# GpSimd accumulate-DMA path for the softmax denominators: the instructions issued ahead of each gather

A Trainium2 kernel in raw Bass, reviewed for correctness before it was run.

## The reference

~~~python
import numpy as np
import jax
import jax.numpy as jnp
def _softmax(x, axis=-1):
    return jax.nn.softmax(x, axis=axis)
def _gelu(x):
    return jax.nn.gelu(x, approximate=True)
def _silu(x):
    return jax.nn.silu(x)
def _sigmoid(x):
    return jax.nn.sigmoid(x)
def _layernorm(x, axis=-1, eps=1e-05):
    m = jnp.mean(x, axis=axis, keepdims=True)
    v = jnp.var(x, axis=axis, keepdims=True)
    return (x - m) / jnp.sqrt(v + eps)
def _scatter_add(tgt, idx, src, axis=0):
    return tgt.at[idx].add(src)
def _segment_sum(src, seg, n):
    return jax.ops.segment_sum(src, seg, n)
kernel_name = 'mk_seq_postln_d1_jaxref_r4_151869'
def setup_inputs(seed: int=0):
    np.random.seed(seed)
    _w = jnp.asarray
    def _L0_attn_setup():
        import jax, jax.numpy as jnp
        import numpy as np
        D = 512
        HQ = 16
        HKV = 4
        HEAD_DIM = D // HQ
        REP = HQ // HKV
        key = jax.random.key(seed)
        kx, kq, kk, kv, ko = jax.random.split(key, 5)
        B, S = (2, 512)
        scale = 1.0 / np.sqrt(D)
        return {'x': jax.random.normal(kx, (B, S, D), dtype=jnp.float32), 'Wq': jax.random.normal(kq, (D, HQ * HEAD_DIM), dtype=jnp.float32) * scale, 'Wk': jax.random.normal(kk, (D, HKV * HEAD_DIM), dtype=jnp.float32) * scale, 'Wv': jax.random.normal(kv, (D, HKV * HEAD_DIM), dtype=jnp.float32) * scale, 'Wo': jax.random.normal(ko, (D, D), dtype=jnp.float32) * scale}
    _L0_attn_in = _L0_attn_setup()
    def _L0_ffn_setup():
        import jax, jax.numpy as jnp
        import numpy as np
        QMAX = 127.0
        QMIN = -128.0
        key = jax.random.key(seed)
        k1, k2, k3 = jax.random.split(key, 3)
        B, N, D, O = (4, 1024, 512, 512)
        x = jax.random.normal(k1, (B, N, D), dtype=jnp.float32)
        weight = jax.random.normal(k2, (O, D), dtype=jnp.float32)
        bias = jax.random.normal(k3, (O,), dtype=jnp.float32)
        return {'x': x, 'weight': weight, 'bias': bias}
    _L0_ffn_in = _L0_ffn_setup()
    _d = {'L0_attn_x': _L0_attn_in['x'], 'L0_attn_Wq': _L0_attn_in['Wq'], 'L0_attn_Wk': _L0_attn_in['Wk'], 'L0_attn_Wv': _L0_attn_in['Wv'], 'L0_attn_Wo': _L0_attn_in['Wo'], 'L0_ffn_weight': _L0_ffn_in['weight'], 'L0_ffn_bias': _L0_ffn_in['bias']}
    _x0 = _d['L0_attn_x']
    _d['L0_attn_x'] = jax.random.normal(jax.random.fold_in(jax.random.key(seed), 1), (8, 512, 512), dtype=_x0.dtype)
    del _x0
    return _d
def reference(L0_attn_x, L0_attn_Wq, L0_attn_Wk, L0_attn_Wv, L0_attn_Wo, L0_ffn_weight, L0_ffn_bias):
    def _L0_attn_ref(x, Wq, Wk, Wv, Wo):
        import jax, jax.numpy as jnp
        import numpy as np
        D = 512
        HQ = 16
        HKV = 4
        HEAD_DIM = D // HQ
        REP = HQ // HKV
        B, S, _ = x.shape
        q = (x @ Wq).reshape(B, S, HQ, HEAD_DIM).transpose(0, 2, 1, 3)
        k = (x @ Wk).reshape(B, S, HKV, HEAD_DIM).transpose(0, 2, 1, 3)
        v = (x @ Wv).reshape(B, S, HKV, HEAD_DIM).transpose(0, 2, 1, 3)
        k = jnp.repeat(k, REP, axis=1)
        v = jnp.repeat(v, REP, axis=1)
        scores = jnp.einsum('bhqd,bhkd->bhqk', q, k) / jnp.sqrt(jnp.asarray(HEAD_DIM, dtype=x.dtype))
        attn = jax.nn.softmax(scores, axis=-1)
        out = jnp.einsum('bhqk,bhkd->bhqd', attn, v)
        out = out.transpose(0, 2, 1, 3).reshape(B, S, HQ * HEAD_DIM)
        return out @ Wo
    def _L0_ffn_ref(x, weight, bias):
        import jax, jax.numpy as jnp
        import numpy as np
        QMAX = 127.0
        QMIN = -128.0
        w_max = jnp.clip(jnp.max(jnp.abs(weight), axis=1, keepdims=True), 1e-08, None)
        w_scale = w_max / QMAX
        w_q = jnp.clip(jnp.round(weight / w_scale), QMIN, QMAX).astype(jnp.int8)
        w_scale = w_scale.squeeze(1).astype(jnp.float32)
        x_max = jnp.max(jnp.abs(x), axis=2, keepdims=True)
        x_scale = jnp.maximum(x_max / QMAX, 1e-12)
        x_q = jnp.clip(jnp.round(x / x_scale), QMIN, QMAX).astype(jnp.int8)
        acc = jnp.einsum('bnd,od->bno', x_q.astype(jnp.int32), w_q.astype(jnp.int32))
        y = acc.astype(jnp.float32) * x_scale.astype(jnp.float32) * w_scale[None, None, :]
        y = y + bias
        return y.astype(x.dtype)
    x = L0_attn_x
    x = _layernorm(x + _L0_attn_ref(x, L0_attn_Wq, L0_attn_Wk, L0_attn_Wv, L0_attn_Wo), axis=-1)
    x = _layernorm(x + _L0_ffn_ref(x, L0_ffn_weight, L0_ffn_bias), axis=-1)
    return x
_drawn_inputs = setup_inputs
def setup_inputs(seed=0):
    import zlib
    import numpy as np
    out = dict(_drawn_inputs(seed))
    spreads = {}
    factors = {}
    for name, (base, spread) in spreads.items():
        noise = np.random.default_rng([zlib.crc32(name.encode()), seed]).standard_normal(out[name].shape)
        drawn = base * np.exp(spread * noise) if base else spread * noise
        out[name] = jnp.asarray(drawn.astype(out[name].dtype))
    for name, factor in factors.items():
        out[name] = (out[name] * factor).astype(out[name].dtype)
    return out
~~~

## The kernel before

This version passed the check below.

Parts that the change does not touch are left out, as marked.

~~~python
from contextlib import ExitStack
import concourse.bass as bass
from concourse import mybir
F32 = mybir.dt.float32
F32R = mybir.dt.float32r
BF16 = mybir.dt.bfloat16
ALU = mybir.AluOpType
ACT = mybir.ActivationFunctionType
AX_X = mybir.AxisListType.X
P = 128
HEAD = 32
NKV = 4
LN_EPS = 1e-5
QMAX = 127.0
QMIN = -128.0
FREE = 1
ROUND = 12582912.0
K, Q0, V, VT, Q1, Q2, Q3 = 4, 5, 6, 7, 8, 9, 10
FRONT = 11
SPLIT_AT = {0: 0, 1: 1, 2: 2, 3: 3, K: 4, Q0: 5, Q1: 6, Q2: 7, Q3: 8}
SPLITS = 9
Q_JOB = (Q0, Q1, Q2, Q3)
LEAD = 24
FIRST_LEAD = 16
FIRST_Q2_AFTER = (1, 5, 7, 9)
PV_AT = 1
MIDDLE = dict(
# ... lines 28 to 44 left out
    res1_dve=(16, 28, 40, 51),
    stats1_dve=(18, 29, 41, 52),
    rstd1_pool=(19, 30, 43, 54),
    norm1_act=(19, 31, 43, 54),
    maxx_dve=(21, 32, 43, 55),
    round_act=(21, 33, 45, 57),
    xq_pe=(23, 35, 46, 58),
    xq_act=(23, 35, 46, 58),
    add_bias_dve=(22, 35, 45, 57),
    ffn_pe=(24, 36, 47, 60),
    rescale_dve=(24, 36, 47, 60),
    res2_dve=(24, 36, 48, 61),
    stats2_dve=(25, 36, 48, 62),
    rstd2_pool=(26, 36, 52, 63),
    norm2_act=(29, 44, 52, 63))
FIRST = dict(
    front_pe={Q3: (0, 1, 2, 3), 0: (6,), 1: (10,), 2: (12,), 3: (16,), K: (18, 19, 20), Q0: (23, 25), V: (29, 31,
        32), VT: (34,), Q1: (37, 39, 40), Q2: (43, 44, 47, 48)},
    front_act={Q3: 3, 0: 7, 1: 10, 2: 12, 3: 15, K: 20, Q0: 26, V: 32, VT: 34, Q1: 39, Q2: 49},
    front_dve={Q3: 4, 0: 9, 1: 11, 2: 13, 3: 16, K: 21, Q0: 27, Q1: 41, Q2: 49},
    sums_pe=(14, 22, 35, 51),
    inv_act=(15, 22, 35, 50),
    correct_dve=(19, 23, 37, 53),
    scale_dve=(21, 26, 44, 56),
    norm_dve=(22, 32, 46, 59),
    o_act=(1, 17, 34, 49),
    max_pe=(9, 25, 40, 56),
    max_hi_act=(9, 25, 39, 56),
    max_lo_dve=(10, 27, 39, 57))
LAST = dict(
    front_pe={Q3: (0, 1)},
    front_act={Q3: 2},
    front_dve={Q3: 4},
    sums_pe=(7, 22, 38, 55),
    inv_act=(7, 22, 39, 55),
    correct_dve=(9, 23, 42, 56),
    scale_dve=(9, 27, 42, 60),
    norm_dve=(9, 31, 42, 60),
    o_act=(3, 18, 36, 49),
    max_pe=(10, 25, 44, 60),
    max_hi_act=(10, 27, 44, 54),
    max_lo_dve=(10, 27, 44, 51),
    o_hi_act=(10, 20, 32, 40),
    o_lo_dve=(12, 22, 36, 47),
    wo_pe=((13, 14, 16), (26, 27, 28), (39, 40), (50, 51, 52)),
    load_sp=(18, 24, 42, 50),
    res1_dve=(16, 28, 41, 52),
    stats1_dve=(17, 29, 41, 52),
    rstd1_pool=(18, 31, 42, 55),
    norm1_act=(20, 32, 43, 55),
    maxx_dve=(20, 32, 43, 57),
    round_act=(21, 33, 45, 57),
    xq_pe=(22, 35, 46, 59),
    xq_act=(22, 35, 46, 59),
    add_bias_dve=(22, 34, 47, 57),
    ffn_pe=(24, 36, 47, 61),
    rescale_dve=(24, 36, 48, 61),
    res2_dve=(25, 37, 49, 62),
    stats2_dve=(26, 37, 55, 62),
    rstd2_pool=(29, 42, 57, 62),
    norm2_act=(29, 43, 57, 63))
def plan_of(front, tail):
    return MIDDLE if front and tail else FIRST if front else LAST
WO_HI_ACT = (6, 8, 10, 13)
WO_LO_DVE = (9, 11, 12, 14)
PREPARE_DVE = 15
SPREAD_SCALES = 23
WEIGHT_T_PE = (26, 34, 42, 47)
LAST_HI_ACT = (37, 44, 60)
LAST_LO_DVE = (39, 47, 61)
LAST_WO_PE = (47, 57, 58)
LAST_STEPS = dict(res1=0, rstd1=0, norm1=4, bias=5, maxx=6, round=7, xqt=8, xq=9, ffn=10, rescale=12, res2=14,
                  rstd2=15, norm2=15)
LAST_TILE = 2
LAST_TAIL = [(step, t) for _, t, step in sorted((at + t * LAST_TILE, t, step) for t in range(4) for step, at in LAST_STEPS.items())]
def attention_ffn_kernel(nc, x, wq, wk, wv, wo, w_ffn, bias_ffn, out):
    B, S, D = x.shape
    KC = D // P
    QT = S // P
    GROUPS = D // (NKV * HEAD)
    STEPS = GROUPS * QT
    UNITS = STEPS * NKV
    SCALE = float(HEAD) ** -0.5
    STACK = 3 * HEAD
    STACK_M = STACK + 2
    STACKED = 16 * 3 * NKV
    GATHERED = 16 * (QT - 2)
    PASSES = 3 * KC
    assert (D, S, GROUPS, QT, KC) == (512, 512, 4, 4, 4) and B % 2 == 0
    with ExitStack() as ctx:
        def sb(name, shape, dt=F32):
            return ctx.enter_context(nc.sbuf_tensor(name, shape, dt))
        def bank(name, n=1):
            return ctx.enter_context(nc.psum_tensor(name, [P, n, 512], F32))
        def sem(name):
            return ctx.enter_context(nc.semaphore(name))
        ident = sb("ident", [P, P])
        ones = sb("ones", [P, P])
        wq_hi, wq_lo = (sb(f"wq_{h}", [P, KC, GROUPS, P], F32R) for h in ("hi", "lo"))
        wkv_hi, wkv_lo = (sb(f"wkv_{h}", [P, KC, 2, P], F32R) for h in ("hi", "lo"))
        wo_hi, wo_lo = (sb(f"wo_{h}", [P, GROUPS, D], F32R) for h in ("hi", "lo"))
        w_int = sb("w_int", [P, KC, D], BF16)
        w_scale = sb("w_scale", [P, D])
        bias = sb("bias", [P, D])
        w_stat = sb("w_stat", [P, 3, KC])
        x_tok = sb("x_tok", [P, QT, D])
        x_hi, x_lo = (sb(f"x_{h}", [P, KC, S], F32R) for h in ("hi", "lo"))
        q_parts = sb("q_parts", [P, 2, S])
        k_parts = sb("k_parts", [P, 2, S])
        q_stack = sb("q_stack", [P, GROUPS, NKV, S], F32R)
        k_stack = sb("k_stack", [P, 2, NKV, S], F32R)
        v_tok = sb("v_tok", [P, 2, QT, P])
        row_max = sb("row_max", [P, 2, NKV * QT])
        neg_max = sb("neg_max", [NKV * QT, 2, P])
        probs = sb("probs", [P, QT, NKV, S])
        prob_sum = sb("prob_sum", [P, NKV, S])
        inv_sum = sb("inv_sum", [P, S])
        one_ish = sb("one_ish", [P, S])
        o_norm = sb("o_norm", [P, 2, GROUPS, S])
        o_hi, o_lo = (sb(f"o_{h}", [P, GROUPS, P], F32R) for h in ("hi", "lo"))
        stats = sb("stats", [P, QT, 6])
        mv1, mv2 = sb("mv1", [P, QT, 2]), sb("mv2", [P, QT, 2])
        rs1, rs2 = sb("rs1", [P, QT, 4]), sb("rs2", [P, QT, 4])
        small = sb("small", [P, 3])
        stack_mark = sb("stack_mark", [P, 3])
        freed_mark = sb("freed_mark", [P, 6])
        x_scale = sb("x_scale", [P, QT, 3])
        s_bank, st_bank = bank("s_bank", 2), bank("st_bank", 2)
        o_bank, z_bank, front_bank, tail_bank = (bank(n)[:, 0, :] for n in ("o_bank", "z_bank", "front_bank", "tail_bank"))
        y_sb, xn_sb, z_sb, u_sb = (sb(n, [P, D]) for n in ("y_sb", "xn_sb", "z_sb", "u_sb"))
        xq_sb = sb("xq_sb", [P, KC, P], BF16)
        one_set = dict(y=y_sb[:], xn=xn_sb[:], z=z_sb[:], u=u_sb[:], xq=xq_sb[:], bank=tail_bank)
        last_sets = [dict(y=x_tok[:, t, :], xn=probs[:, 0, t, :], z=probs[:, 1, t, :], u=probs[:, 2, t, :],
                          xq=probs[:, 3, t, 0:D // 2].bitcast(BF16).rearrange("p (c t) -> p c t", c=KC),
                          bank=(front_bank, s_bank[:, 0, :], s_bank[:, 1, :], tail_bank)[t]) for t in range(QT)]
        first_bank = {0: front_bank, 1: tail_bank, 2: s_bank[:, 0, :], 3: s_bank[:, 1, :], K: st_bank[:, 0, :],
                      Q0: st_bank[:, 1, :], V: o_bank, VT: front_bank, Q1: tail_bank, Q2: o_bank}
        first_parts = {V: probs[:, 2, 0:1, :], Q1: probs[:, 2, 1:3, :], Q2: probs[:, 3, 0:2, :]}
        wq_raw, wkv_raw, wo_raw, wf_raw = probs[:, 0], probs[:, 1], o_norm[:, 0], o_norm[:, 1]
        consts_set, ident_set = sem("consts_set"), sem("ident_set")
        wq_in, wo_in, wf_in, bias_in = (sem(n) for n in ("wq_in", "wo_in", "wf_in", "bias_in"))
        wkv_in = (sem("wk_in"), sem("wv_in"))
        wkv_hi_done, wkv_lo_done, wq_hi_done, wq_lo_done = (sem(n) for n in ("wkv_hi_done", "wkv_lo_done", "wq_hi_done", "wq_lo_done"))
        wo_hi_done, wo_lo_done = sem("wo_hi_done"), sem("wo_lo_done")
        w_max_done, w_stat_done, w_diag_done, w_bcast = (sem(n) for n in ("w_max_done", "w_stat_done", "w_diag_done", "w_bcast"))
        w_rounded, w_clipped, w_t_done, w_t_read = (sem(n) for n in ("w_rounded", "w_clipped", "w_t_done", "w_t_read"))
        x_tok_in = [sem(f"x_tok_in{n}") for n in range(QT)]
        front_done, front_hi, front_lo = sem("front_done"), sem("front_hi"), sem("front_lo")
        q_stacked = [sem(f"q_stacked{i}") for i in range(GROUPS)]
        k_stacked = sem("k_stacked")
        first_k_stacked = [sem(f"first_k_stacked{j}") for j in range(NKV)]
        first_q_stacked = [sem(f"first_q_stacked{j}") for j in range(NKV)]
        first_q2_stacked = sem("first_q2_stacked")
        s_done, max_done = sem("s_done"), sem("max_done")
        mt_done, mh_done, ml_done = sem("mt_done"), sem("mh_done"), sem("ml_done")
        m_stacked = [sem(f"m_stacked{i}") for i in range(GROUPS)]
        st_done, exp_done, pv_done, o_read = sem("st_done"), sem("exp_done"), sem("pv_done"), sem("o_read")
        pair_done, gathered = sem("pair_done"), sem("gathered")
        z_done, ln_done, inv_done = sem("z_done"), sem("ln_done"), sem("inv_done")
        correct_done, scaled_done, norm_done = sem("correct_done"), sem("scaled_done"), sem("norm_done")
        o_hi_done, o_lo_done, wo_done = sem("o_hi_done"), sem("o_lo_done"), sem("wo_done")
        last_hi_done, last_lo_done = sem("last_hi_done"), sem("last_lo_done")
        x_res_in, y_done, mv1_done, mv2_done = (sem(n) for n in ("x_res_in", "y_done", "mv1_done", "mv2_done"))
        rs1_done, rs2_done = sem("rs1_done"), sem("rs2_done")
        xn_done, xmax_done, xsc_done, xinv_done = sem("xn_done"), sem("xmax_done"), sem("xsc_done"), sem("xinv_done")
        xb_done, round_done, xqt_done, xqt_read = sem("xb_done"), sem("round_done"), sem("xqt_done"), sem("xqt_read")
        ffn_done, u_done, z2_done = (sem(n) for n in ("ffn_done", "u_done", "z2_done"))
        out_done, out_stored = sem("out_done"), sem("out_stored")
        def wait(eng, s, value):
            if not (isinstance(value, int) and value <= 0):
                eng.wait_ge(s, value)
        def leads_of(b, p, u):
            if isinstance(b, int) and b == 0 and u < LEAD - FIRST_LEAD:
                places = (FIRST_LEAD + 2 * u, FIRST_LEAD + 2 * u + 1)
            elif is_last(b) and u + LEAD >= UNITS:
                places = ()
            else:
                places = (u + LEAD,)
            for place in places:
                over, n = divmod(place, UNITS)
                yield b + over, (p + over) % 2, n // (QT * NKV), n // QT % NKV, n % QT
        def before(b, p, i):
            return (b, p, i - 1) if i else (b - 1, 1 - p, GROUPS - 1)
        def buffers(b, t):
            return last_sets[t] if isinstance(b, int) and b == B - 1 else one_set
        def is_last(b):
            return isinstance(b, int) and b == B - 1
        def stack_heads(eng, heads, dst, parts, done):
            for j in heads:
                for r, part in enumerate(parts):
                    eng.dma_start(dst[r * HEAD:(r + 1) * HEAD, j, :].bitcast(F32),
                                  part[j * HEAD:(j + 1) * HEAD, :]).then_inc(done, 16)
        def first_stack_k(eng, j):
            eng.wait_ge(front_lo, SPLIT_AT[K] + 1)
            hi, lo = k_parts[:, 0, :], k_parts[:, 1, :]
            stack_heads(eng, (j,), k_stack[:, 0, :, :], (hi, lo, hi), first_k_stacked[j])
        def first_stack_q(eng, j):
            eng.wait_ge(front_lo, SPLIT_AT[Q0] + 1)
            hi, lo = q_parts[:, 0, :], q_parts[:, 1, :]
            stack_heads(eng, (j,), q_stack[:, 0, :, :], (hi, hi, lo), first_q_stacked[j])
        block = ctx.enter_context(nc.Block())
        @block.tensor
        def _(pe):
            def share(part, parts):
                return range(PASSES * part // parts, PASSES * (part + 1) // parts)
            def passes(dst, a_hi, a_lo, b_hi, b_lo, numbers):
                for n in numbers:
                    c, m = divmod(n, 3)
                    left, right = ((a_hi, b_hi), (a_hi, b_lo), (a_lo, b_hi))[m]
                    last = nc.tensor.matmul(dst, left(c), right(c), start=(n == 0), stop=(n == PASSES - 1))
                return last
            def front_job(b, f, to, v_parts, numbers=range(PASSES)):
                if f < K:
                    pe.wait_ge(x_tok_in[f], b * 16 + 16)
                    for c in range(KC):
                        last = nc.tensor.transpose(to[:, c * P:(c + 1) * P], x_tok[:, f, c * P:(c + 1) * P], ident[:])
                elif f == VT:
                    for t in range(QT):
                        last = nc.tensor.transpose(to[:, t * P:(t + 1) * P], v_parts[:, 0, t * P:(t + 1) * P], ident[:])
                else:
                    if f in (K, V):
                        n = int(f == V)
                        w_hi, w_lo = (lambda c: wkv_hi[:, c, n, :]), (lambda c: wkv_lo[:, c, n, :])
                    else:
                        n = Q_JOB.index(f)
                        w_hi, w_lo = (lambda c: wq_hi[:, c, n, :]), (lambda c: wq_lo[:, c, n, :])
                    last = passes(to, w_hi, w_lo, lambda c: x_hi[:, c, :], lambda c: x_lo[:, c, :], numbers)
                if numbers.stop == PASSES:
                    last.then_inc(front_done, 1)
            def front_in_turn(b, f, part, parts):
                if part == 0:
                    if f in (VT, Q1):
                        wait(pe, front_hi, b * FRONT + f)
                    else:
                        wait(pe, front_lo, b * SPLITS + (SPLIT_AT[Q0] + 1 if f == V else SPLIT_AT[f]))
                    if isinstance(b, int) and b == 0:
                        pe.wait_ge(wq_lo_done, GROUPS)
                front_job(b, f, front_bank, k_parts, share(part, parts) if f >= K and f != VT else range(PASSES))
            def scores(b, p, i, j, qt):
                if qt == 0 and isinstance(b, int) and b == 0 and i == 0:
                    pe.wait_ge(first_k_stacked[j], STACKED // NKV)
                    pe.wait_ge(first_q_stacked[j], STACKED // NKV)
                elif qt == 0:
                    pe.wait_ge(q_stacked[i], (b + 1) * STACKED)
                    if i == 0 and j == 0:
                        pe.wait_ge(k_stacked, (b + 1) * STACKED)
                wait(pe, max_done, b * UNITS + (i * NKV + j) * QT + qt - 1)
                nc.tensor.matmul(s_bank[:, qt % 2, :], q_stack[0:STACK, i, j, qt * P:(qt + 1) * P],
                                 k_stack[0:STACK, p, j, :], start=True, stop=True).then_inc(s_done, 1)
            def scores_t(b, p, u):
                i, kt, j = u // (QT * NKV), u // NKV % QT, u % NKV
# ... lines 296 to 619 left out
        def _(dve):
# ... lines 621 to 673 left out
            def residual1(b, t):
# ... lines 675 to 679 left out
                dve.wait_ge(wo_done, FREE + n + 1)
                nc.vector.tensor_tensor(w["y"], w["bank"], w["y"], ALU.add).then_inc(y_done, 1)
            def statistics(t, source, mv, done):
                nc.vector.bn_stats(stats[:, t, :], source)
# ... lines 684 to 698 left out
            def add_bias(b, t):
                w, n = buffers(b, t), b * QT + t
                dve.wait_ge(xn_done, n + 1)
                if not is_last(b):
                    dve.wait_ge(out_done, FREE + n)
                nc.vector.tensor_tensor(w["z"], w["xn"], bias[:], ALU.add).then_inc(xb_done, 1)
            def rescale(b, t):
                w, n = buffers(b, t), b * QT + t
# ... lines 707 to 711 left out
            def residual2(b, t):
                w, n = buffers(b, t), b * QT + t
                dve.wait_ge(u_done, FREE + n + 1)
                dve.wait_ge(xb_done, FREE + n + 1)
                nc.vector.tensor_tensor(w["z"], w["u"], w["z"], ALU.add).then_inc(z2_done, 1)
            def statistics2(b, t):
                dve.wait_ge(z2_done, b * QT + t + 1)
                statistics(t, buffers(b, t)["z"], mv2, mv2_done)
            def prepare_ffn_weight(n):
                if n < KC:
                    if n == 0:
                        dve.wait_ge(wf_in, 16)
                        dve.wait_ge(bias_in, 16)
                    nc.vector.tensor_reduce(w_stat[:, 0, n:n + 1], wf_raw[:, n, :], AX_X, ALU.max,
                                            apply_absolute_value=True).then_inc(w_max_done, 1)
                elif n == KC:
                    dve.wait_ge(w_max_done, KC)
                    nc.vector.tensor_scalar(w_stat[:, 1, :], w_stat[:, 0, :], 1e-8, 1.0 / QMAX, ALU.max,
                                            ALU.mult).then_inc(w_stat_done, 1)
                    dve.wait_ge(w_stat_done, 1)
                    nc.vector.reciprocal(w_stat[:, 2, :], w_stat[:, 1, :]).then_inc(w_stat_done, 1)
                elif n == KC + 1:
                    dve.wait_ge(w_stat_done, 2)
                    for o in range(KC):
                        nc.vector.tensor_scalar(xn_sb[:, o * P:(o + 1) * P], ident[:], w_stat[:, 1, o:o + 1], None,
                                                ALU.mult).then_inc(w_diag_done, 1)
                elif n < 2 * KC + 2:
                    o = n - KC - 2
                    nc.vector.tensor_scalar(wf_raw[:, o, :], wf_raw[:, o, :], w_stat[:, 2, o:o + 1], ROUND, ALU.mult,
                                            ALU.add).then_inc(w_rounded, 1)
                    dve.wait_ge(w_rounded, o + 1)
                    nc.vector.tensor_scalar(wf_raw[:, o, :], wf_raw[:, o, :], ROUND + QMAX, ROUND + QMIN, ALU.min,
                                            ALU.max).then_inc(w_clipped, 1)
            def segment(b, p, front, tail):
                plan = plan_of(front, tail)
                for u in range(UNITS):
                    for lead in leads_of(b, p, u):
                        row_maxima(*lead)
                    if u in plan["max_lo_dve"]:
                        i = plan["max_lo_dve"].index(u) + 1
                        if i < GROUPS or front:
                            max_lo(b + i // GROUPS, i % GROUPS)
                    for i in range(GROUPS):
                        gb, gp, gi = before(b, p, i)
                        if (i or tail) and u == plan["correct_dve"][i]:
                            correct(gb, gi)
                        if (i or tail) and u == plan["scale_dve"][i]:
                            scale_o(gb, gp, gi)
                        if (i or tail) and u == plan["norm_dve"][i]:
                            normalize(gb, gp, gi)
                    for f, unit in plan["front_dve"].items():
                        if u == unit and (front or f == Q3):
                            front_part(b if f == Q3 else b + 1, f, front_bank, k_parts if f == K else q_parts)
                    for t in range(QT):
                        if tail and u == plan["o_lo_dve"][t]:
                            o_split_lo(b - 1, 1 - p, t)
                        if tail and u == plan["res1_dve"][t]:
                            residual1(b - 1, t)
                        if tail and u == plan["stats1_dve"][t]:
                            statistics1(b - 1, t)
                        if tail and u == plan["maxx_dve"][t]:
                            scale_of_x(b - 1, t)
                        if tail and u == plan["add_bias_dve"][t]:
                            add_bias(b - 1, t)
                        if tail and u == plan["rescale_dve"][t]:
                            rescale(b - 1, t)
                        if tail and u == plan["res2_dve"][t]:
                            residual2(b - 1, t)
                        if tail and u == plan["stats2_dve"][t]:
                            statistics2(b - 1, t)
                        if not tail and u == WO_LO_DVE[t]:
                            dve.wait_ge(wo_hi_done, t + 1)
                            nc.vector.tensor_tensor(wo_lo[:, t, :], wo_raw[:, t, :], wo_hi[:, t, :].bitcast(F32),
                                                    ALU.subtract).then_inc(wo_lo_done, 1)
                        if not front and t < QT - 1 and u == LAST_LO_DVE[t]:
                            last_split_lo(t)
                    if not tail and u >= PREPARE_DVE:
                        prepare_ffn_weight(u - PREPARE_DVE)
            for n, value in enumerate((-0.5, LN_EPS, -1.0)):
                last = nc.vector.memset(small[:, n:n + 1], value)
            last.then_inc(consts_set, 1)
            nc.vector.memset(ones[:], 1.0).then_inc(consts_set, 1)
            for n, freed in enumerate((u_done, wo_done, xb_done, out_done, out_stored, xqt_done)):
                nc.vector.memset(freed_mark[:, n:n + 1], 0.0).then_inc(freed, FREE)
            nc.vector.memset(k_stack[STACK:P, :, :, :].bitcast(F32), 1.0).then_inc(consts_set, 1)
            first_front(0)
            first_front(1)
            wkv_part(0)
            first_front(2)
            first_front(3)
            wq_part(0)
            first_front(K)
            wkv_part(1)
            first_front(Q0)
            wq_part(1)
            wq_part(2)
            wq_part(3)
            first_front(Q1)
            for n in range(FIRST_LEAD):
                row_maxima(0, 0, 0, n // QT, n % QT)
                if n == FIRST_Q2_AFTER[-1] + 1:
                    first_front(Q2)
            max_lo(0, 0)
            segment(0, 0, front=True, tail=False)
            with dve.Fori(1, B - 2, 2) as b:
                segment(b, 1, front=True, tail=True)
                segment(b + 1, 0, front=True, tail=True)
            segment(B - 1, 1, front=False, tail=True)
            correct(B - 1, GROUPS - 1)
            scale_o(B - 1, 1, GROUPS - 1)
            normalize(B - 1, 1, GROUPS - 1)
            last_split_lo(GROUPS - 1)
            for step, t in LAST_TAIL:
                if step == "res1":
                    residual1(B - 1, t)
                    statistics1(B - 1, t)
                if step == "maxx":
                    scale_of_x(B - 1, t)
                if step == "rescale":
                    rescale(B - 1, t)
                if step == "res2":
                    residual2(B - 1, t)
                    statistics2(B - 1, t)
        @block.gpsimd
        def _(pool):
            def add_probs(b, s, j):
                i, kt = divmod(s, QT)
                wait(pool, z_done, b * GROUPS + i)
                pool.wait_ge(exp_done, b * UNITS + s * NKV + j + 1)
                nc.gpsimd.tensor_tensor(prob_sum[:, j, :], probs[:, 0, j, :], probs[:, kt, j, :], ALU.add).then_inc(pair_done, 1)
            def gather_probs(b, s):
                i, kt = divmod(s, QT)
                pool.wait_ge(consts_set, 3)
                if kt == 2:
                    pool.wait_ge(pair_done, (b * GROUPS + i + 1) * NKV)
                else:
                    pool.wait_ge(gathered, (b * GROUPS + i) * GATHERED + 16 * (kt - 2))
                pool.wait_ge(exp_done, b * UNITS + (s + 1) * NKV)
                pool.dma_start(prob_sum[:], probs[:, kt, :, :], accum_op=ALU.add).then_inc(gathered, 16)
            def inv_std(n, t, mv, mv_done, rs, done):
                pool.wait_ge(mv_done, n + 1)
                nc.gpsimd.tensor_tensor(rs[:, t, 3:4], mv[:, t, 0:1], small[:, 2:3], ALU.mult)
                nc.gpsimd.tensor_tensor(rs[:, t, 0:1], mv[:, t, 1:2], small[:, 1:2], ALU.add)
                pool.drain()
                nc.gpsimd.tensor_tensor(rs[:, t, 1:2], rs[:, t, 0:1], small[:, 0:1], ALU.pow)
                pool.drain()
                nc.gpsimd.tensor_tensor(rs[:, t, 2:3], rs[:, t, 3:4], rs[:, t, 1:2], ALU.mult).then_inc(done, 1)
            def segment(b, front, tail):
                plan = plan_of(front, tail)
                for u in range(UNITS):
                    s, j = divmod(u, NKV)
                    for t in range(QT):
                        if tail and u == plan["rstd1_pool"][t]:
                            inv_std((b - 1) * QT + t, t, mv1, mv1_done, rs1, rs1_done)
                        if tail and u == plan["rstd2_pool"][t]:
                            inv_std((b - 1) * QT + t, t, mv2, mv2_done, rs2, rs2_done)
                    pb, ps = (b, s - 1) if s else (b - 1, STEPS - 1)
                    if ps % QT == 1 and (s > 0 or tail):
                        add_probs(pb, ps, j)
                    if ps % QT > 1 and j == 0 and (s > 0 or tail) and (front or s == 0 or ps < STEPS - 2):
                        gather_probs(pb, ps)
            nc.gpsimd.memset(ident[:], 0.0).then_inc(ident_set, 1)
            pool.wait_ge(ident_set, 1)
            nc.gpsimd.affine_select(out=ident[:], in_=ident[:], compare_op=ALU.not_equal, fill=1.0, base=0,
                                    pattern=[[-1, P]], channel_multiplier=1).then_inc(ident_set, 1)
            pool.wait_ge(consts_set, 3)
            for j in range(NKV):
                pool.dma_start(wo_raw[j * HEAD:(j + 1) * HEAD, :, :],
                               wo[j * P:(j + 1) * P, :].rearrange("(i r) n -> r i n", i=GROUPS)).then_inc(wo_in, 16)
            first_stack_k(pool, 2)
            first_stack_k(pool, 3)
            first_stack_q(pool, 3)
            pool.wait_ge(front_lo, SPLIT_AT[Q2] + 1)
            hi, lo = first_parts[Q2][:, 0, :], first_parts[Q2][:, 1, :]
            stack_heads(pool, range(NKV), q_stack[:, 2, :, :], (hi, hi, lo), first_q2_stacked)
            pool.wait_ge(m_stacked[0], 32)
            pool.dma_start(wf_raw, w_ffn.rearrange("(o p) d -> p o d", p=P)).then_inc(wf_in, 16)
            pool.dma_start(bias[:], bias_ffn.rearrange("(a n) -> a n", a=1).to_broadcast([P, D])).then_inc(bias_in, 16)
            for j in range(NKV):
                pool.wait_ge(first_k_stacked[j], STACKED // NKV)
                pool.wait_ge(first_q_stacked[j], STACKED // NKV)
            nc.gpsimd.memset(stack_mark[:, 0:1], 0.0).then_inc(k_stacked, STACKED)
            nc.gpsimd.memset(stack_mark[:, 1:2], 0.0).then_inc(q_stacked[0], STACKED)
            pool.wait_ge(first_q2_stacked, STACKED)
            nc.gpsimd.memset(stack_mark[:, 2:3], 0.0).then_inc(q_stacked[2], STACKED)
            segment(0, front=True, tail=False)
            with pool.Fori(1, B - 2, 2) as b:
                segment(b, front=True, tail=True)
                segment(b + 1, front=True, tail=True)
            segment(B - 1, front=False, tail=True)
            for step, t in LAST_TAIL:
                n = (B - 1) * QT + t
                if step == "rstd1":
                    inv_std(n, t, mv1, mv1_done, rs1, rs1_done)
                if step == "bias":
                    w = last_sets[t]
                    pool.wait_ge(xn_done, n + 1)
                    nc.gpsimd.tensor_tensor(w["z"], w["xn"], bias[:], ALU.add).then_inc(xb_done, 1)
                if step == "rstd2":
                    inv_std(n, t, mv2, mv2_done, rs2, rs2_done)
        @block.sync
        def _(sp):
            def load_x(b, t):
                wait(sp, front_done, (b - 1) * FRONT + t + 1)
                sp.dma_start(x_tok[:, t, :], x[b, t * P:(t + 1) * P, :]).then_inc(x_tok_in[t], 16)
            def stack_front(b, p, f, parts):
                sp.wait_ge(front_lo, b * SPLITS + SPLIT_AT[f] + 1)
                hi, lo = parts[:, 0, :], parts[:, 1, :]
                if f == K:
                    stack_heads(sp, range(NKV), k_stack[:, p, :, :], (hi, lo, hi), k_stacked)
                else:
                    i = Q_JOB.index(f)
                    stack_heads(sp, range(NKV), q_stack[:, i, :, :], (hi, hi, lo), q_stacked[i])
            def stack_max(b, i):
                sp.wait_ge(ml_done, b * GROUPS + i + 1)
                for n in range(2):
                    sp.dma_start(q_stack[STACK + n:STACK + n + 1, i, :, :].bitcast(F32), neg_max[:, n, :]).then_inc(m_stacked[i], 16)
            def load_residual(b, t):
                sp.wait_ge(xqt_done, FREE + b * QT + t)
                sp.dma_start(y_sb[:], x[b, t * P:(t + 1) * P, :]).then_inc(x_res_in, 16)
            def store(b, t):
                sp.wait_ge(out_done, FREE + b * QT + t + 1)
                sp.dma_start(out[b, t * P:(t + 1) * P, :], buffers(b, t)["u"]).then_inc(out_stored, 16)
            def segment(b, p, front, tail):
                plan = plan_of(front, tail)
                for u in range(UNITS):
                    if u == 0:
                        for t in range(QT):
                            if front:
                                load_x(b + 1, t)
                            else:
                                sp.wait_ge(front_done, b * FRONT + t + 1)
                                sp.dma_start(x_tok[:, t, :], x[b, t * P:(t + 1) * P, :]).then_inc(x_tok_in[t], 16)
                    for t in range(QT):
                        if tail and u == plan["load_sp"][t]:
                            load_residual(b - 1, t)
                        if tail and u == plan["norm2_act"][t]:
                            store(b - 1, t)
                    if u in plan["max_lo_dve"]:
                        i = plan["max_lo_dve"].index(u) + 1
                        if i < GROUPS or front:
                            stack_max(b + i // GROUPS, i % GROUPS)
                    for f, unit in plan["front_dve"].items():
                        if f >= K and u == unit and (front or f == Q3):
                            stack_front(b if f == Q3 else b + 1, p if f == Q3 else 1 - p, f, k_parts if f == K else q_parts)
            load_x(0, 0)
            load_x(0, 1)
            sp.dma_start(wkv_raw[:, :, 0:P], wk.rearrange("(c p) n -> p c n", p=P)).then_inc(wkv_in[0], 16)
            load_x(0, 2)
            load_x(0, 3)
            sp.dma_start(wq_raw, wq.rearrange("(c p) n -> p c n", p=P)).then_inc(wq_in, 16)
            sp.dma_start(wkv_raw[:, :, P:2 * P], wv.rearrange("(c p) n -> p c n", p=P)).then_inc(wkv_in[1], 16)
            sp.wait_ge(consts_set, 3)
            first_stack_k(sp, 0)
            first_stack_k(sp, 1)
            first_stack_q(sp, 0)
            first_stack_q(sp, 1)
            first_stack_q(sp, 2)
            stack_front(0, 0, Q1, first_parts[Q1])
            stack_max(0, 0)
            segment(0, 0, front=True, tail=False)
            with sp.Fori(1, B - 2, 2) as b:
                segment(b, 1, front=True, tail=True)
                segment(b + 1, 0, front=True, tail=True)
# ... lines 976 to 979 left out
_INS = ["L0_attn_x", "L0_attn_Wq", "L0_attn_Wk", "L0_attn_Wv", "L0_attn_Wo", "L0_ffn_weight", "L0_ffn_bias"]
def kernel(**inputs):
# ... lines 982 to 987 left out
    for name in _INS:
        a = _np.ascontiguousarray(inputs[name])
        arrays[f"in_{name}"] = a
        args.append(nc.dram_tensor(f"in_{name}", a.shape, _mybir.dt.from_np(a.dtype), kind="ExternalInput").ap())
    shape = tuple(inputs["L0_attn_x"].shape)
    args.append(nc.dram_tensor("out_0", shape, _mybir.dt.float32, kind="ExternalOutput").ap())
# ... lines 994 to 997 left out
~~~

## The change

The softmax denominator is built on the GpSimd queue: `add_probs` sums the first two key tiles into `prob_sum`, then `gather_probs` adds the other two with accumulating DMAs. The change drops the repeated wait on `consts_set`, which the preamble has already met. In its place, after the real waits, it issues one tiny GpSimd add on constants into a new one-column scratch tensor, `gather_mark`. Each accumulating DMA is then preceded by a real engine instruction rather than by a spare wait, and the arithmetic of the kernel stays the same.

~~~diff
--- before.py
+++ after.py
@@ -166,8 +166,9 @@
         mv1, mv2 = sb("mv1", [P, QT, 2]), sb("mv2", [P, QT, 2])
         rs1, rs2 = sb("rs1", [P, QT, 4]), sb("rs2", [P, QT, 4])
         small = sb("small", [P, 3])
         stack_mark = sb("stack_mark", [P, 3])
+        gather_mark = sb("gather_mark", [P, 1])
         freed_mark = sb("freed_mark", [P, 6])
         x_scale = sb("x_scale", [P, QT, 3])
         s_bank, st_bank = bank("s_bank", 2), bank("st_bank", 2)
         o_bank, z_bank, front_bank, tail_bank = (bank(n)[:, 0, :] for n in ("o_bank", "z_bank", "front_bank", "tail_bank"))
@@ -840,14 +841,14 @@
                 pool.wait_ge(exp_done, b * UNITS + s * NKV + j + 1)
                 nc.gpsimd.tensor_tensor(prob_sum[:, j, :], probs[:, 0, j, :], probs[:, kt, j, :], ALU.add).then_inc(pair_done, 1)
             def gather_probs(b, s):
                 i, kt = divmod(s, QT)
-                pool.wait_ge(consts_set, 3)
                 if kt == 2:
                     pool.wait_ge(pair_done, (b * GROUPS + i + 1) * NKV)
                 else:
                     pool.wait_ge(gathered, (b * GROUPS + i) * GATHERED + 16 * (kt - 2))
                 pool.wait_ge(exp_done, b * UNITS + (s + 1) * NKV)
+                nc.gpsimd.tensor_tensor(gather_mark[:], small[:, 0:1], small[:, 0:1], ALU.add)
                 pool.dma_start(prob_sum[:], probs[:, kt, :, :], accum_op=ALU.add).then_inc(gathered, 16)
             def inv_std(n, t, mv, mv_done, rs, done):
                 pool.wait_ge(mv_done, n + 1)
                 nc.gpsimd.tensor_tensor(rs[:, t, 3:4], mv[:, t, 0:1], small[:, 2:3], ALU.mult)
~~~

## The check

The check is the build for the chip, then a run in the instruction-level simulator with its race detector on. The run must end, and the outputs must be finite and agree with the reference within bounds. The ways it can end:

A. it passes
B. a data race: two accesses to the same memory (SBUF, PSUM or DRAM) that nothing orders, a PSUM bank conflict among them
C. a semaphore race: a wait that different increments can meet, or an increment or clear that is not ordered with a wait and can change what the wait sees
D. deadlock or hang: instructions wait on each other for ever, whether the build finds the cycle, the simulator stops, or the run times out
E. NaN or inf turns up in an output or on the way
F. wrong values: finite, but they differ from the reference by more than the check allows
G. a read of memory that was never written or still holds another tile's data, or an access out of bounds
H. the build refuses the kernel: no space, an operand or instruction that the hardware rules do not allow, or a check of the builder such as low-precision accumulation
I. the chip stops the program with an error

## The review, before the run

**Removed wait.** `consts_set` gets three DVE increments: the last `small` memset, `ones`, and the `k_stack` memset. The GpSimd stream runs `pool.wait_ge(consts_set, 3)` before loading `wo_raw`, ahead of every `segment`. No line shown clears or lowers the semaphore, so the wait in `gather_probs` was already met on every trip. Removing it loses no edge.

**Reads of `small[:, 0:1]`.** DVE writes it once, in the preamble. The preamble wait orders that write before any GpSimd read. `inv_std` already reads the same column on the same queue with no further wait. The value is -0.5, so the sum is -1.0, finite and initialised.

**The DMA itself.**
- `prob_sum` is written by `add_probs`, and the kt=2 gather still waits `pair_done >= (b*GROUPS+i+1)*NKV`. That is four increments per group, one per head.
- The kt=3 gather still waits `gathered >= (b*GROUPS+i)*GATHERED + 16`. GATHERED is 32, two DMAs of 16 per group, so it waits for exactly the kt=2 DMA of its own group. The two read-modify-writes stay serial.
- `exp_done >= b*UNITS+(s+1)*NKV` still precedes the DMA. The new add sits between that wait and the DMA in one in-order stream, and the wait stays in program order before both.
- The add touches neither `prob_sum` nor `probs`.

**Semaphores.** The add has no `then_inc`. Counts of `gathered`, `pair_done` and `exp_done` are unchanged, as are the skipped gathers of the last segment (`ps < STEPS - 2`). No new wait exists, so no new cycle can form.

**Space.** The declared tensors come to about 212,528 bytes per partition before padding. The Trainium skill's SBUF page gives 224 KiB active less 16 KiB of descriptor scratch, about 208 KiB. About 300 bytes remain. `gather_mark` needs 4, or 32 to 64 if padded. Padding the other small tensors to 32 bytes adds about 80, so it still fits, but the margin is thin.

**Legality.** The instruction is a GpSimd `tensor_tensor` on `[P, 1]` fp32 SBUF operands with ALU.add, the same form as in `inv_std`. There is no PSUM operand and the start is 4-byte aligned.

**Least trusted place: repeated writes of `gather_mark[:]`.** Nothing reads it, so only write-after-write matters.
- From kt=3 of one group to kt=2 of the next there is a real edge. Four `add_probs` instructions follow on the same engine, and the kt=2 gather waits for their `pair_done`. In-order completion covers the earlier mark.
- From kt=2 to kt=3 within a group the link is weaker. The intervening wait is on `gathered`, raised by a DMA issued after the first mark, not by the mark itself. In segment 0 no `inv_std` drain falls between them.
- A detector that demands a completion edge even for two writes on one engine could object here. The separate columns of `stack_mark` and `freed_mark` show the author avoiding that pattern elsewhere.
- Against it, both writes come from one queue. The Trainium skill's GPSIMD page says each core serves its own 16 partitions and starts the next instruction after finishing its share. The TensorE page calls this queue strict FIFO per Q7. The second write therefore cannot land before the first on any partition.
- The hazard the kernel guards with `pool.drain()` in `inv_std` is a read after a write. No read of `gather_mark` exists.
- A GpSimd DMA wait of full DMA length also separates the two writes.

**Numerics.** No output depends on `gather_mark`. Results should match the earlier version, apart from slightly later gathers. Later gathers only delay consumers that wait on `gathered`.

Chances: A 62, B 26, C 2, D 2, E 1, F 1, G 1, H 4, I 1.

Forecast: A

## The result

The version failed with a data race.

~~~text
RaceCondition: Single-core race (core 0)
WRITE(gather_mark) without proper synchronization with prior op WRITE(gather_mark) which is Pool instruction #42, but this WRITE is only synchronized with Pool instructions through #41.
Prior Instruction I-6339 :  PL TensorTensor wait:S[exp_done]>=12 out=[dt.float32@gather_mark_set:[[1, 128], [1, 1]]] in=[dt.float32@small_set:[[3, 128], [1, 1]], dt.float32@small_set:[[3, 128], [1, 1]]] op=AluOpType.add 
Current Instruction I-6343 :  PL TensorTensor wait:S[exp_done]>=16 out=[dt.float32@gather_mark_set:[[1, 128], [1, 1]]] in=[dt.float32@small_set:[[3, 128], [1, 1]], dt.float32@small_set:[[3, 128], [1, 1]]] op=AluOpType.add 
~~~

## The repair

A later version passed the same check. Against the failing version:

~~~diff
--- before.py
+++ after.py
@@ -841,18 +841,19 @@
                 pool.wait_ge(exp_done, b * UNITS + s * NKV + j + 1)
                 nc.gpsimd.tensor_tensor(prob_sum[:, j, :], probs[:, 0, j, :], probs[:, kt, j, :], ALU.add).then_inc(pair_done, 1)
             def gather_probs(b, s):
                 i, kt = divmod(s, QT)
                 if kt == 2:
                     pool.wait_ge(pair_done, (b * GROUPS + i + 1) * NKV)
                 else:
                     pool.wait_ge(gathered, (b * GROUPS + i) * GATHERED + 16 * (kt - 2))
                 pool.wait_ge(exp_done, b * UNITS + (s + 1) * NKV)
+                pool.drain()
                 nc.gpsimd.tensor_tensor(gather_mark[:], small[:, 0:1], small[:, 0:1], ALU.add)
                 pool.dma_start(prob_sum[:], probs[:, kt, :, :], accum_op=ALU.add).then_inc(gathered, 16)
             def inv_std(n, t, mv, mv_done, rs, done):
                 pool.wait_ge(mv_done, n + 1)
                 nc.gpsimd.tensor_tensor(rs[:, t, 3:4], mv[:, t, 0:1], small[:, 2:3], ALU.mult)
                 nc.gpsimd.tensor_tensor(rs[:, t, 0:1], mv[:, t, 1:2], small[:, 1:2], ALU.add)
                 pool.drain()
                 nc.gpsimd.tensor_tensor(rs[:, t, 1:2], rs[:, t, 0:1], small[:, 0:1], ALU.pow)
                 pool.drain()
~~~

## Why

The fault is the added line `nc.gpsimd.tensor_tensor(gather_mark[:], small[:, 0:1], small[:, 0:1], ALU.add)`. It writes the same one-column tensor on every call of `gather_probs` and carries no `then_inc`. No semaphore therefore reports directly that one of these writes has finished.

The message fixes the place. The mark follows `pool.wait_ge(exp_done, b * UNITS + (s + 1) * NKV)`. With b = 0 and NKV = 4, `exp_done>=12` gives s = 2, which is group 0, kt = 2. `exp_done>=16` gives s = 3, which is group 0, kt = 3. The two writes are the first two marks of the kernel.

In the GpSimd stream of segment 0, the four `add_probs` of s = 1 are issued in units 8 to 11, since `ps` is s − 1 there. Unit 12 calls `gather_probs(0, 2)` and unit 16 calls `gather_probs(0, 3)`. Units 13 to 15 issue nothing: `ps` is 2, so `add_probs` is skipped, and `j` is not 0. `inv_std` needs `tail`, which is false, so its drains are absent too.

What the second mark knows comes from its waits. `pool.wait_ge(gathered, ...)` evaluates to 16, raised by the kt = 2 DMA. That DMA comes after the first mark in the queue, but no wait or drain stands between them. Of the GpSimd engine's instructions, its completion therefore proves only those known to be complete when it was issued. The kt = 2 gather had waited for `pair_done` 4, that is, the fourth `add_probs`, the engine instruction directly before the mark. This agrees with the tool's figures: synchronised through #41, while the mark is #42. That #41 is exactly that `add_probs` is a reading of the code, since the message does not name it. The `exp_done` wait added no later knowledge of the GpSimd engine.

The repair adds one line, `pool.drain()`, before the mark. The Trainium skill's PSUM page says a drain waits for the engine to go fully idle. The earlier mark is therefore complete before the next is issued, in either kind of gather. This supplies the missing order between the writes and does not merely hide the pair from the check. The drain is the only difference from the failing version, and the version with the drain passed.

The removed `pool.wait_ge(consts_set, 3)` has nothing to do with the failure. The repair does not restore it, and the same wait stands in the GpSimd preamble.

The repair also leaves the mark itself in place, although no printed line reads `gather_mark`. Dropping the mark would remove the racing pair as well; that is not run without the `consts_set` wait.

The evidence does not settle whether the pair from kt = 3 to the next group's kt = 2 would also have been refused. Four `add_probs` and a `pair_done` wait lie between those two, but the run stopped at the first race. It also does not settle whether the drain is needed in both kinds of gather.

## On a chip

Probably only the checker objects. The Trainium skill's GPSIMD page says each core serves its own 16 partitions and starts the next instruction when it has finished its share, and the warning there concerns reading partitions that another core wrote. By the code, both writes store the same sum of the same constant and no printed line reads `gather_mark`, so even a swapped order would change nothing; no chip run is shown.

## The review in hindsight

The review found the exact pair, kt = 2 to kt = 3 in segment 0, and said why the link was weak: `gathered` is raised "by a DMA issued after the first mark, not by the mark itself". It gave B 26 and then chose A.

The wrong step is to let "The second write therefore cannot land before the first on any partition." decide the forecast. The sentence may well hold for the hardware, but the check asks for a completion edge between the two accesses. Nothing the review cited showed that the detector would count GpSimd queue order as one.

"A GpSimd DMA wait of full DMA length also separates the two writes" is elapsed time, not an edge, as the review's own earlier sentence showed.

It listed "The add has no `then_inc`" under semaphore counts, where it is right, but did not add there that no semaphore then reports the write itself.

The code pointed the other way. The preamble puts `pool.wait_ge(ident_set, 1)` between two GpSimd instructions that write `ident`, and `inv_std` drains between dependent steps. Those cases include reads, so they do not prove the rule for pure overwrites, but nothing printed showed an unsynchronised GpSimd overwrite being accepted.

## What to carry to other kernels

Under this check, two GpSimd writes to the same bytes from one queue were refused for want of a completion edge, even though nothing reads the bytes. This is not shown for every engine: the accumulating matmuls in `passes` write the same PSUM bytes with no wait between them, and that code passed. For every added scratch or marker write, check that a wait on a semaphore raised by it or by a later compute instruction of its engine, or a drain, comes before the next write to those bytes, or that each write has separate bytes. A wait on a DMA issued after an engine instruction does not show that the instruction finished, unless something ordered the DMA behind its completion. When judging such a pair, ask what the detector can derive from the waits, apart from what the hardware would do.
